# A change to a kernel

A Trainium2 kernel in raw Bass. Each change is traced through the code before it is run; then its result is given, and at the end why.

## The inputs

The reference program's inputs, by name, type and shape:

~~~text
x: float32 [1, 512, 512]
ctx_1024: float32 [1, 8192, 512]
itok_BxS_0_4095: int32 [1, 512]
itok_BxS2_1_4095: int32 [1, 8192]
L0_xattn_W_q: float32 [512, 512]
L0_xattn_b_q: float32 [512]
L0_xattn_W_kv: float32 [512, 1024]
L0_xattn_b_kv: float32 [1024]
L0_xattn_W_o: float32 [512, 512]
L0_xattn_b_o: float32 [512]
L0_attn_w_qkv: float32 [512, 1536]
L0_attn_w_o: float32 [512, 512]
L0_attn_log_scale: float32 [16]
L0_ffn_router_w: float32 [32, 512]
L0_ffn_router_bias: float32 [32]
L0_ffn_gate_w: float32 [32, 128, 512]
L0_ffn_up_w: float32 [32, 128, 512]
L0_ffn_down_w: float32 [32, 512, 128]
L0_ffn_sgate_w: float32 [512, 512]
L0_ffn_sup_w: float32 [512, 512]
L0_ffn_sdown_w: float32 [512, 512]
~~~

## The kernel

This version passes the check below. Parts that the changes do not touch are left out, as marked.

~~~python
import math
from contextlib import ExitStack
import concourse.bass as bass
from concourse import mybir
F32 = mybir.dt.float32
F32R = mybir.dt.float32r
I32 = mybir.dt.int32
ALU = mybir.AluOpType
ACT = mybir.ActivationFunctionType
AX = mybir.AxisListType.X
T = 512
D = 512
NKEY = 8192
NCH = 16
NE = 36
SCALE = 1.0 / math.sqrt(32.0)
EPS = 1e-5
MAGIC = 12582912.0
INV2PI = 0.15915494309189535
P2A = 6.28125
P2B = 0.0019350051879882812
P2C = 3.019915981956753e-07
HALF_PI = 1.5707963267948966
NEG = -1.0e30
class Engine:
    def __init__(self, e, sem):
        self.e, self.sem, self.n, self.seen = e, sem, 0, {}
    def wait(self, *marks):
        for m in marks:
            if m is None:
                continue
            if isinstance(m, list):
                self.wait(*m)
                continue
            sem, value = m
            if self.seen.get(id(sem), 0) < value:
                self.e.wait_ge(sem, value)
                self.seen[id(sem)] = value
    def sig(self, ins):
        self.n += 1
        ins.then_inc(self.sem, 1)
        return (self.sem, self.n)
    def last(self):
        return (self.sem, self.n) if self.n else None
class Lane:
    def __init__(self, sem):
        self.sem, self.n = sem, 0
    def dma(self, q, out, in_):
        out, in_ = (a.bitcast(F32) if a.dtype == F32R else a for a in (out, in_))
        q.e.dma_start(out, in_).then_inc(self.sem, 16)
        self.n += 16
        return (self.sem, self.n)
def build(nc, A, out):
    top = ExitStack()
    with top:
        def sem(name):
            return top.enter_context(nc.semaphore(name))
        PE = Engine(nc.tensor, sem("pe_done"))
        DV = Engine(nc.vector, sem("dve_done"))
        AC = Engine(nc.scalar, sem("act_done"))
        PL = Engine(nc.gpsimd, sem("pool_done"))
        SP = Engine(nc.sync, sem("sp_done"))
        lanes = []
        def lane(name):
            lanes.append(Lane(sem(name)))
            return lanes[-1]
        def stack():
            st = ExitStack()
            def sb(name, shape, dt=F32):
                return st.enter_context(nc.sbuf_tensor(name, shape, dt))
            return st, sb
        def barrier(but=()):
            marks = [x.last() for x in (PE, DV, AC, PL)] + [(l.sem, l.n) for l in lanes if l.n and l not in but]
            for x in (PE, DV, AC, PL, SP):
                x.wait(marks)
        def split(src, hi, lo, ready, free=None, lo_engine=None):
            AC.wait(ready, free)
            m = AC.sig(nc.scalar.copy(hi, src))
            x = lo_engine or DV
            x.wait(ready, free, m)
            return x.sig(x.e.tensor_tensor(lo, src, hi.bitcast(F32), ALU.subtract))
        def mm3(o, lh, ll, rh, rl, nk, first=True, last=True, between=None):
            for k in range(nk):
                for i, (a_, b_) in enumerate(((lh, rh), (lh, rl), (ll, rh))):
                    ins = nc.tensor.matmul(o, a_(k), b_(k), start=first and k + i == 0,
                                           stop=last and k == nk - 1 and i == 2)
                    if between and k + i < nk + 1:
                        between()
            return ins
        kscr = nc.dram_tensor("kscr", (4, NCH, 2, 128, 512), F32, kind="Internal").ap()
        vscr = nc.dram_tensor("vscr", (4, NCH, 128, 512), F32, kind="Internal").ap()
        cscr = nc.dram_tensor("cscr", (8, 2, 2, 16, 2, 512), F32, kind="Internal").ap()
        qscr = nc.dram_tensor("qscr", (4, 128, 4, 512), F32, kind="Internal").ap()
        wscr = nc.dram_tensor("wscr", (NE, 512), F32, kind="Internal").ap()
        PS = top.enter_context(nc.psum_tensor("PS", [128, 8, 512], F32))
# ... lines 96 to 99 left out
        X = sbp("X", [128, 4, 512])
# ... lines 101 to 104 left out
        hpi = sbp("hpi", [128, 1])
        l_c = lane("l_const")
        l_a = lane("l_a")
        l_b = lane("l_b")
        l_w = lane("l_w")
        t_const = l_c.dma(SP, ident[:, :], A["c_ident"])
        t_const = l_c.dma(SP, cst[:, :], A["cst"])
# ... lines 112 to 115 left out
        def warm(n, bank):
            for i in range(n):
                nc.tensor.matmul(PS[:, bank, 0:128], ident[:, :], ident[:, :], start=True, stop=True)
        def normalize(src, xn, t, ready):
            DV.wait(ready)
            m = DV.sig(nc.vector.bn_stats(st6[:, t, :], src[:, t, :]))
            DV.wait(m)
            m = DV.sig(nc.vector.bn_aggr(mv[:, t, :], st6[:, t, :]))
            AC.wait(m, t_eps)
            m = AC.sig(nc.scalar.activation(rstd[:, t:t + 1], mv[:, t, 1:2], ACT.Sqrt, bias=epst[:, 0:1]))
            DV.wait(m)
            m = DV.sig(nc.vector.reciprocal(rstd[:, t:t + 1], rstd[:, t:t + 1]))
            DV.wait(m)
            return DV.sig(nc.vector.tensor_scalar(xn[:, t, :], src[:, t, :], mv[:, t, 0:1], rstd[:, t:t + 1],
                                                  ALU.subtract, ALU.mult))
        def transpose_tile(xn, hT, lT, t, ready):
            PE.wait(ready, t_const)
            for c in range(4):
                ins = nc.tensor.transpose(PS[:, 4 + t, c * 128:(c + 1) * 128], xn[:, t, c * 128:(c + 1) * 128], ident[:, :])
            cols = slice(t * 128, (t + 1) * 128)
            return split(PS[:, 4 + t, :].rearrange("p (c n) -> p c n", c=4), hT[:, :, cols], lT[:, :, cols], PE.sig(ins))
        def transpose_split(blk, hT, lT, ready, free=None):
            PE.wait(ready, t_const, free)
            tr = []
            for c in range(4):
                for t in range(4):
                    ins = nc.tensor.transpose(PS[:, c, t * 128:(t + 1) * 128], blk(t, c), ident[:, :])
                tr.append(PE.sig(ins))
            done = []
            for c in range(4):
                done.append(split(PS[:, c, :], hT[:, c, :], lT[:, c, :], tr[c], free))
            return done
        cross, sbc = stack()
        nm = sbc("nm", [128, 16, 4])
        R = [sbc(f"R{i}", [128, 4, 512], F32R) for i in range(4)]
# ... lines 151 to 153 left out
        Wl = sbt("Wl", [128, 4, 1024], F32R)
        khd = [sbt(f"khd{i}", [128, 4, 768], F32R) for i in range(2)]
        kh = [x_[:, :, 0:512] for x_ in khd]
        kl = sbt("kl", [128, 4, 512], F32R)
        qe = sbt("qe", [128, 4, 512])
        s1, sb1 = stack()
        mpart = sb1("mpart", [128, 16, 4, NCH])
        qh = sb1("qh", [128, 4, 512], F32R)
        ql = sb1("ql", [128, 4, 512], F32R)
        rel = [sb1(f"rel{i}", [128, 2, 2, 256]) for i in range(2)]
        l_q = lane("l_q")
        def write_parts(q, ln, parts, first=0):
            for i, p_ in enumerate(parts):
                m_ = ln.dma(q, qscr[first + i], p_[:, :, :])
            return m_
        def Qs(p_, ix, cols=slice(0, 512)):
            x_ = (Wh, Wl)[ix // 8]
            o_ = ix % 8 * 512
            return x_[p_, o_ // 1024, o_ % 1024 + cols.start:o_ % 1024 + cols.stop]
        s1b, sbx = stack()
        y = [sbx(f"y{i}", [128, 4, 512]) for i in range(1)]
        yh, yl = R[0:2], R[2:4]
        kr = [sbx(f"kr{i}", [128, 4, 512]) for i in range(2)]
        ks, vo = cs2[:, 0, :, :], [cs2[:, 1, :, :]]
        cs = [sbx(f"cs{i}", [128, 2, 512]) for i in range(2)]
        ang = sbx("ang", [128, 1536])
        nn = sbx("nn", [128, 1536])
        cosv = sbx("cosv", [128, 1536])
        sinv = sbx("sinv", [128, 1536])
        wq, wk, wv, xn, qsw = y[0], vo[0], kr[1], ks, ks
        xh, xl, wqh, wql = yh[1], yl[1], kh[1], kl
        posi = sinv[:, :].bitcast(I32)
        l_wv = lane("l_wv")
        wkv_ = A["wkv"].rearrange("(k p) n -> p k n", p=128)
        t_wq = l_w.dma(SP, wq[:, :, :], A["wq"].rearrange("(k p) n -> p k n", p=128))
# ... lines 189 to 192 left out
        tp = l_b.dma(AC, posi[:, 1024:1536], A["pos_q"].to_broadcast([128, 512]))
        t_wk = lane("l_wk").dma(SP, wk[:, :, :], wkv_[:, :, 0:512])
        t_wv = l_wv.dma(SP, wv[:, :, :], wkv_[:, :, 512:1024])
        AC.wait(t_wq)
        m = AC.sig(nc.scalar.copy(wqh[:, :, :], wq[:, :, :]))
        PL.wait(t_wq, m)
        t_wqs = PL.sig(nc.gpsimd.tensor_tensor(wql[:, :, :], wq[:, :, :], wqh[:, :, :].bitcast(F32), ALU.subtract))
        PE.wait(t_const)
        warm(22, 7)
        t_n = [normalize(X, xn, t, t_x) for t in range(4)]
        t_q = [transpose_tile(xn, xh, xl, t, t_n[t]) for t in range(4)]
        t_wks = split(wk[:, :, :], Wh[:, :, 0:512], Wl[:, :, 0:512], t_wk)
        t_wvs = split(wv[:, :, :], Wh[:, :, 512:1024], Wl[:, :, 512:1024], t_wv, None, PL)
        DV.wait(tp, t_const)
        m = DV.sig(nc.vector.tensor_copy(ang[:, :], posi))
        DV.wait(m)
        DV.sig(nc.vector.tensor_scalar(ang[:, 0:1024], ang[:, 0:1024], cst[:, 0:1], None, ALU.mult))
        m = DV.sig(nc.vector.tensor_scalar(ang[:, 1024:1536], ang[:, 1024:1536], cst[:, 3:4], None, ALU.mult))
        DV.wait(m)
        m = DV.sig(nc.vector.tensor_scalar(nn[:, :], ang[:, :], INV2PI, MAGIC, ALU.mult, ALU.add))
        DV.wait(m)
        m = DV.sig(nc.vector.tensor_scalar(nn[:, :], nn[:, :], MAGIC, None, ALU.subtract))
        for part in (P2A, P2B, P2C):
            DV.wait(m)
            m = DV.sig(nc.vector.scalar_tensor_tensor(ang[:, :], nn[:, :], -part, ang[:, :], ALU.mult, ALU.add))
        DV.wait(m)
        m = DV.sig(nc.vector.tensor_scalar(ang[:, :], ang[:, :], 3.1415925, -3.1415925, ALU.min, ALU.max))
        t_ang = m
        l_t = lane("l_table")
        l_y = lane("l_y")
        SP.wait(t_wqs)
        t_y0 = l_y.dma(SP, y[0][:, :, :], A["y"][0].rearrange("p (k n) -> p k n", k=4))
        t_y0s = split(y[0][:, :, :], yh[0][:, :, :], yl[0][:, :, :], t_y0, None, PL)
        PE.wait(t_q, t_wqs)
        ev = []
        for g in range(4):
# ... lines 229 to 231 left out
            AC.wait(t_qp)
            ev.append(AC.sig(nc.scalar.activation(qe[:, g, :], PS[:, 4 + g, :], ACT.Identity, bias=cst[:, 8 + g:9 + g])))
        def swap(q, ln, dst, src):
            for r in range(0, 128, 32):
                ln.dma(q, dst[r:r + 16, :, :], src[r + 16:r + 32, :, :])
                m_ = ln.dma(q, dst[r + 16:r + 32, :, :], src[r:r + 16, :, :])
            return m_
        AC.wait(t_ang)
        m = AC.sig(nc.scalar.activation(cosv[:, :], ang[:, :], ACT.Abs))
        AC.sig(nc.scalar.activation(sinv[:, :], ang[:, :], ACT.Sin))
        AC.wait(m, t_eps)
        t_cs = AC.sig(nc.scalar.activation(cosv[:, :], cosv[:, :], ACT.Sin, scale=-1.0, bias=hpi[:, 0:1]))
        DV.wait(t_cs)
        DV.sig(nc.vector.tensor_scalar(nn[:, 0:1024], sinv[:, 0:1024], -1.0, None, ALU.mult))
        t_sgn = DV.sig(nc.vector.tensor_scalar(nn[:, 1024:1536], sinv[:, 1024:1536], cst[:, 20:21], None, ALU.mult))
        SP.wait(t_y0s)
        t_y1 = l_y.dma(SP, y[0][:, :, :], A["y"][1].rearrange("p (k n) -> p k n", k=4))
        SP.wait(ev, t_q)
        t_sw = swap(SP, l_q, qsw, qe)
        SP.wait(t_cs, t_sgn)
        for s in range(2):
            for hf in range(2):
                for t, src in ((0, cosv), (1, nn if s == 0 else sinv)):
                    t_cscr = l_t.dma(SP, cscr[:, hf, s, :, t, :], src[:, hf * 512:(hf + 1) * 512])
        cosq, sinq = cosv[:, 1024:1536], nn[:, 1024:1536]
        DV.wait(ev, t_cs, t_sgn, t_sw)
        for g in range(4):
            a = DV.sig(nc.vector.tensor_tensor(qe[:, g, :], qe[:, g, :], cosq, ALU.mult))
            b = DV.sig(nc.vector.tensor_tensor(qsw[:, g, :], qsw[:, g, :], sinq, ALU.mult))
            DV.wait(a, b)
            t_qrot = DV.sig(nc.vector.tensor_tensor(qe[:, g, :], qe[:, g, :], qsw[:, g, :], ALU.add))
        def query_parts():
            t_qs = split(qe[:, :, :], qh[:, :, :], ql[:, :, :], t_qrot)
            SP.wait(t_qs)
            return t_qs, write_parts(SP, l_q, (qh, ql))
        l_cs = [lane(f"l_cs{i}") for i in range(2)]
        l_sw = lane("l_sw")
        l_ko = lane("l_ko")
        l_vo = lane("l_vo")
        yin, yhm, ylm, csm = {}, {}, {}, {}
        k_use, kh_out, kl_out, v_out, khm, khd_m, kl_m = {}, {}, {}, {}, {}, {}, {}
        kev, ropes, ropes_done = {}, {}, {}
        maxfree, cycle, half = [None] * 3, [0], {}
        bank = [0, ev[2:4]]
        k_use[-1] = t_qp
        slot, events = [0], {}
        def at_slot(n, fn, *a_):
            events.setdefault(n, []).append((fn, a_))
        def tick():
            for fn, a_ in events.pop(slot[0], []):
                fn(*a_)
            slot[0] += 1
        def load_y(c):
            if c < NCH:
                SP.wait(yhm.get(c - 1), ylm.get(c - 1))
                yin[c] = l_y.dma(SP, y[0][:, :, :], A["y"][c].rearrange("p (k n) -> p k n", k=4))
        def load_cs(c):
            if c < NCH:
                SP.wait(ropes_done.get(c - 2))
                for r in range(0, 128, 32):
                    csm[c] = l_cs[c % 2].dma(SP, cs[c % 2][r:r + 32, :, :],
                                             cscr[c // 2, c % 2].rearrange("s f t n -> (s f) t n"))
        def y_high(c, k):
            AC.wait(yin[c], k_use.get(c - 2))
            yhm[c] = AC.sig(nc.scalar.copy(yh[c % 2][:, k, :], y[0][:, k, :]))
        def y_low(c):
            PL.wait(yin[c], k_use.get(c - 2), yhm[c])
            ylm[c] = PL.sig(nc.gpsimd.tensor_tensor(yl[c % 2][:, :, :], y[0][:, :, :], yh[c % 2][:, :, :].bitcast(F32),
                                                    ALU.subtract))
            load_y(c + 1)
        def rope(c):
            SP.wait(kev[c], t_qrot, ropes_done.get(c - 1))
            t_sw = swap(SP, l_sw, ks, kr[c % 2])
            PL.wait(kev[c], csm[c])
            cosb = cs[c % 2][:, 0, :]
            sinb = cs[c % 2][:, 1, :]
            PL.wait(t_sw)
            ropes[c] = []
            for g in range(4):
                a = PL.sig(nc.gpsimd.tensor_tensor(kr[c % 2][:, g, :], kr[c % 2][:, g, :], cosb, ALU.mult))
                b_ = PL.sig(nc.gpsimd.tensor_tensor(ks[:, g, :], ks[:, g, :], sinb, ALU.mult))
                PL.wait(a, b_)
                ropes[c].append(PL.sig(nc.gpsimd.tensor_tensor(kr[c % 2][:, g, :], kr[c % 2][:, g, :], ks[:, g, :], ALU.add)))
            ropes_done[c] = ropes[c][3]
            load_cs(c + 2)
        def key_high(c, g):
            x_ = khd[c % 2]
            AC.wait(ropes[c][g], max_last.get(c - 2), kh_out.get(c - 2))
            khm[c, g] = AC.sig(nc.scalar.copy(x_[:, g, 0:512], kr[c % 2][:, g, :]))
            DV.wait(ropes[c][g], max_last.get(c - 2))
            khd_m[c, g] = DV.sig(nc.vector.tensor_tensor(x_[:, g, 512:768], kr[c % 2][:, g, 0:256], kr[c % 2][:, g, 256:512],
                                                         ALU.subtract))
        def key_low(c):
            PL.wait(khm[c, 3], kl_out.get(c - 1))
            kl_m[c] = PL.sig(nc.gpsimd.tensor_tensor(kl[:, :, :], kr[c % 2][:, :, :], kh[c % 2][:, :, :].bitcast(F32),
                                                     ALU.subtract))
            SP.wait(khm[c, 3])
            kh_out[c] = l_ko.dma(SP, kscr[:, c, 0].rearrange("g p n -> p g n"), kh[c % 2][:, :, :])
            SP.wait(kl_m[c])
            kl_out[c] = l_ko.dma(SP, kscr[:, c, 1].rearrange("g p n -> p g n"), kl[:, :, :])
        def score_pairs(c, g, qp, which, left, right):
            for t in range(2):
                qt = 2 * qp + t
                for hd in range(4):
                    rows = slice(32 * hd, 32 * hd + 32)
                    keys = slice(256, 512) if hd // 2 == which else slice(512, 768)
                    o = PS[:, 2 * (left if hd // 2 == which else right) + hd % 2, t * 256:(t + 1) * 256]
                    ins = nc.tensor.matmul(o, qh[rows, g, qt * 128:(qt + 1) * 128], khd[c % 2][rows, g, keys],
                                           start=True, stop=True)
            return PE.sig(ins)
        def relu(i, b, m):
            AC.wait(m)
            return AC.sig(nc.scalar.activation(rel[i][:, :, :, :],
                                               PS[:, 2 * b:2 * b + 2, :].rearrange("p j (t n) -> p j t n", t=2), ACT.Relu))
        def larger(c, g, qp, hp, i, b, *marks):
            DV.wait(*marks)
            for j in range(2):
                for t in range(2):
                    m = DV.sig(nc.vector.tensor_tensor_reduce(
                        out=rel[i][:, j, t, :], in0=PS[:, 2 * b + j, t * 256:(t + 1) * 256], in1=rel[i][:, j, t, :],
                        scale=1.0, scalar=NEG, op0=ALU.add, op1=ALU.max,
                        accum_out=mpart[:, 4 * (2 * hp + j) + g, 2 * qp + t, c:c + 1]))
            return m
        def maxima_1(c, i):
            g, qp = i // 2, i % 2
            r = [(cycle[0] + j) % 3 for j in range(3)]
            PE.wait(t_qsplit, khm[c, g], khd_m[c, g], maxfree[r[0]], maxfree[r[1]])
            m = score_pairs(c, g, qp, 0, r[0], r[1])
            half[c, i] = r, relu(0, r[1], m)
        def maxima_2(c, i):
            g, qp = i // 2, i % 2
            r, t_r = half.pop((c, i))
            cycle[0] += 1
            PE.wait(maxfree[r[2]], t_r)
            max_last[c] = m = score_pairs(c, g, qp, 1, r[1], r[2])
            maxfree[r[2]] = t_l = relu(1, r[2], m)
            maxfree[r[1]] = larger(c, g, qp, 1, 0, r[1], m, t_r)
            maxfree[r[0]] = larger(c, g, qp, 0, 1, r[0], t_l)
        max_last = {}
        kp = [kh[0], kl, kh[1]]
        vt = [qe[:, i, :].rearrange("p (j n) -> p j n", j=4) for i in range(3)]
        l_qs = lane("l_qs")
        l_k = [lane(f"l_k{i}") for i in range(3)]
        l_v = [lane(f"l_v{i}") for i in range(3)]
        NB = 4 * NCH
        kin, vin, qk_use, pv_use = {}, {}, {}, {}
        def load_k(n):
            if n >= NB:
                return
            g, c = n // NCH, n % NCH
            i = n % 3
            SP.wait(pv_use.get(n - 3), qk_use.get(n - 3))
            for row, part in ((0, 0), (32, 0), (64, 1)):
                kin[n] = l_k[i].dma(SP, kp[i][row:row + 32, :, :], kscr[g, c, part].rearrange("(h p) n -> p h n", h=4))
            vin[n] = l_v[i].dma(SP, vt[i], vscr[g, c].rearrange("p (j n) -> p j n", j=4))
        yin[1], yhm[0], ylm[0] = t_y1, t_y0s, t_y0s
        SP.wait(t_cscr)
        load_cs(0)
        load_cs(1)
        PE.wait(ev, t_wks, t_wvs)
        AC.wait(t_wks, t_wvs)
        def at(u, m, fn, *a_):
            at_slot(12 * u + m, fn, *a_)
        for c in range(NCH):
            if c + 1 < NCH:
                for k in range(4):
                    at(8 * c + k, 4, y_high, c + 1, k)
                at(8 * c + 3, 4, y_low, c + 1)
            at(8 * c + 3, 11, rope, c)
            for g in range(4):
                at(8 * c + 8 + g, 8, key_high, c, g)
            at(8 * c + 11, 11, key_low, c)
            for i in range(8):
                at(8 * c + 9 + i, 2, maxima_1, c, i)
                at(8 * c + 9 + i, 7, maxima_2, c, i)
        for c in range(NCH):
            kev[c] = []
            for u in range(8):
                b = bank[0] % 2
                bank[0] += 1
                PE.wait(yhm[c], ylm[c], bank[1][b])
                H, L = yh[c % 2], yl[c % 2]
                if u < 4:
                    ins = mm3(PS[:, 6 + b, :], lambda k: Wh[:, k, u * 128:(u + 1) * 128],
                              lambda k: Wl[:, k, u * 128:(u + 1) * 128], lambda k: H[:, k, :], lambda k: L[:, k, :], 4,
                              between=tick)
                else:
                    j = u - 4
                    ins = mm3(PS[:, 6 + b, :], lambda k: H[:, k, j * 128:(j + 1) * 128],
                              lambda k: L[:, k, j * 128:(j + 1) * 128], lambda k: Wh[:, k, 512:1024],
                              lambda k: Wl[:, k, 512:1024], 4, between=tick)
                m = PE.sig(ins)
                k_use[c] = m
                AC.wait(m)
                if u < 4:
                    AC.wait(kl_m.get(c - 2))
                    m = AC.sig(nc.scalar.activation(kr[c % 2][:, u, :], PS[:, 6 + b, :], ACT.Identity,
                                                    bias=cst[:, 12 + u:13 + u]))
                    kev[c].append(m)
                else:
                    AC.wait(v_out.get(c - 1))
                    m = AC.sig(nc.scalar.copy(vo[0][:, :, (u - 4) * 128:(u - 3) * 128],
                                              PS[:, 6 + b, :].rearrange("p (g n) -> p g n", g=4)))
                bank[1][b] = m
                if c == 0 and u == 3:
                    t_qsplit, t_qout = query_parts()
                tick()
            SP.wait(m)
            v_out[c] = l_vo.dma(SP, vscr[:, c].rearrange("g p n -> p g n"), vo[0][:, :, :])
        while events:
            tick()
        SP.wait(k_use[NCH - 1], t_qout, kl_out[NCH - 1], max_last[NCH - 2])
        for i, w_ in enumerate((0, 1, 0)):
            for j, x_ in enumerate((Wh, Wl)):
                t_qst = l_qs.dma(SP, x_[32 * i:32 * i + 32, :, :].rearrange("p a b -> p (a b)")
                                 .rearrange("p (h m) -> p h m", h=2),
                                 qscr[w_].rearrange("(j h p) g n -> p j h (g n)", j=2, h=2)[:, j])
        load_k(0)
        load_k(1)
        PL.wait(max_last[NCH - 2], kl_out[NCH - 1])
        for i in range(2):
            PL.sig(nc.gpsimd.memset(kp[i][96:97, :, :].bitcast(F32), 1.0))
        DV.wait(DV.last())
        t_nm = DV.sig(nc.vector.tensor_reduce(nm[:, :, :], mpart[:, :, :, :], AX, ALU.max, negate=True))
        barrier([l_qs] + l_k + l_v)
        s1b.close()
        s1.close()
        s2, sb2 = stack()
        nmT = sb2("nmT", [16, 512], F32R)
        P = [sb2(f"P{i}", [128, 4, 512]) for i in range(4)]
        acc = [[sb2(f"acc{g}{i}", [128, 4, 512]) for i in range(2)] for g in range(2)]
        rec = sb2("rec", [128, 512])
        on = [sb2(f"on{i}", [128, 512]) for i in range(2)]
        pr2 = sb2("pr2", [128, 512])
        tm2 = sb2("tm2", [128, 512])
        n2 = sb2("n2", [128, 512])
        ex = sb2("ex", [128, 4])
        for qt in range(4):
            ins = nc.tensor.transpose(PS[0:16, 0, qt * 128:(qt + 1) * 128], nm[:, :, qt], ident[:, :])
        m = PE.sig(ins)
        warm(18, 1)
        AC.wait(m)
        t_nmT = AC.sig(nc.scalar.copy(nmT[:, :], PS[0:16, 0, :]))
        t_k1 = PL.sig(nc.gpsimd.memset(kp[2][96:97, :, :].bitcast(F32), 1.0))
        SP.wait(t_nmT)
        for j, x_ in enumerate((Wh, Wl)):
            t_qmx = l_q.dma(SP, x_[96:97, :, :], nmT[8 * j:8 * j + 8, :])
        t_pos = l_a.dma(SP, n2[:, :], A["c_pos"].to_broadcast([128, 512]))
        t_wo = l_w.dma(SP, acc[1][0][:, :, :], A["wo_x"].rearrange("(k p) n -> p k n", p=128))
        t_ex = AC.sig(nc.scalar.activation(ex[:, :], cst[:, 4:8], ACT.Exp))
        PL.wait(t_pos, t_ex, t_k1)
        def pool(ins):
            m_ = PL.sig(ins)
            PL.wait(m_)
            return m_
        pool(nc.gpsimd.tensor_scalar(pr2[:, :], n2[:, :], cst[:, 2:3], None, ALU.mult))
        for g in range(4):
            a = cs2[:, 1, g, :]
            pool(nc.gpsimd.tensor_scalar(a, pr2[:, :], ex[:, g:g + 1], None, ALU.mult))
            pool(nc.gpsimd.tensor_scalar(n2[:, :], a, INV2PI, MAGIC, ALU.mult, ALU.add))
            pool(nc.gpsimd.tensor_scalar(n2[:, :], n2[:, :], MAGIC, None, ALU.subtract))
            for part in (P2A, P2B, P2C):
                pool(nc.gpsimd.tensor_scalar(tm2[:, :], n2[:, :], part, None, ALU.mult))
                pool(nc.gpsimd.tensor_tensor(a, a, tm2[:, :], ALU.subtract))
            t_ang2 = pool(nc.gpsimd.tensor_scalar(a, a, 3.1415925, -3.1415925, ALU.min, ALU.max))
        spfree = [t_nmT, None, None]
        npair = 0
        Pfree, expm, accm = {}, {}, {}
        O, DEN = PS[:, 6, :], PS[:, 7, :]
# ... lines 501 to 505 left out
        def on_pe(kt):
            return kt % 8 == 7
        def denominators(g):
            PE.wait(accm[64 * g + 62], accm[64 * g + 61])
            for i in range(2):
                for hd in range(4):
                    ins = nc.tensor.matmul(PS[32 * hd:32 * hd + 32, 7, :], ones[:, :], acc[g % 2][i][:, hd, :],
                                           start=False, stop=i == 1)
            accfree[g % 2] = final[g] = PE.sig(ins)
        def outputs(g):
# ... lines 516 to 519 left out
            o = on[g % 2]
            m_ = DV.sig(nc.vector.tensor_tensor(o[:, :], o[:, :], rec[:, :], ALU.mult))
            DV.wait(m_)
            m_ = DV.sig(nc.vector.tensor_scalar(o[:, :], o[:, :], cst[:, 16 + g:17 + g], None, ALU.add))
            DV.wait(m_)
            m_ = DV.sig(nc.vector.tensor_copy(R[0][:, g, :], o[:, :]))
            DV.wait(m_)
            return free, DV.sig(nc.vector.tensor_tensor(R[1][:, g, :], o[:, :], R[0][:, g, :].bitcast(F32), ALU.subtract))
        onm = {}
        def scores(p):
# ... lines 530 to 539 left out
            if j == 3:
                qk_use[n] = m
            AC.wait(m, Pfree.get(s - 4), accm.get(s - 4))
            expm[s, pr] = spfree[b] = AC.sig(nc.scalar.activation(
                P[s % 4][:, 2 * pr:2 * pr + 2, :], PS[:, 2 * b:2 * b + 2, :], ACT.Exp, scale=SCALE))
        def add_up(s):
# ... lines 546 to 555 left out
            else:
                DV.wait(accm[before])
                accm[s] = DV.sig(nc.vector.tensor_tensor(a[:, :, :], a[:, :, :], P[s % 4][:, :, :], ALU.add))
        def values(z):
            n, j = z // 4, z % 4
            g, kt = z // 64, z % 64
            PE.wait(vin[n], expm[z, 0], expm[z, 1])
            if kt == 0:
                PE.wait(onm.get(g - 1))
            for hd in range(4):
                ins = nc.tensor.matmul(PS[32 * hd:32 * hd + 32, 6, :], vt[n % 3][:, j, 32 * hd:32 * hd + 32],
# ... lines 567 to 582 left out
        for p in range(2 * total):
            scores(p)
            if p % 2:
                add_up(p // 2)
                queue.append(p // 2)
                if p // 2 == 8:
                    t_wos = split(acc[1][0][:, :, :], R[2][:, :, :], R[3][:, :, :], t_wo, None, PL)
            if p % 3 < 2:
                continue
# ... lines 592 to 610 left out
        W = [sbe(f"We{i}", [128, 1536]) for i in range(3)]
        l_e = [lane(f"l_e{i}") for i in range(3)]
        rw = sbe("rw", [128, 4, 32])
        rwh = sbe("rwh", [128, 4, 32], F32R)
# ... lines 615 to 618 left out
        QK = [[sbq(f"QK{i}{w_}", [128, 4, 512], F32R) for w_ in "hl"] for i in range(2)]
        def project(extra, xn, hT, lT, between=None):
            if extra is not None:
                for qt in range(4):
                    m_ = DV.sig(nc.vector.tensor_tensor(X[:, qt, :], X[:, qt, :], extra, ALU.add))
                DV.wait(m_)
            norm, done = [], []
            for qt in range(6):
                if qt < 4:
# ... lines 628 to 630 left out
                    DV.wait(PE_m)
                    m_ = DV.sig(nc.vector.tensor_tensor(X[:, qt, :], X[:, qt, :], PS[:, qt, :], ALU.add))
                    norm.append(normalize(X, xn, qt, m_))
                if qt >= 4:
                    warm(6, 7)
                if qt >= 2:
                    done.append(transpose_tile(xn, hT, lT, qt - 2, norm[qt - 2]))
            return done, PE_m
        sz, sbw = stack()
# ... lines 640 to 647 left out
        mkr = sbw("mkr", [128, 256], F32R)
        l_m = lane("l_m")
        mxz = [sbw(f"mxz{i}", [128, 4, 128]) for i in range(2)]
        nmz = [sbw(f"nmz{i}", [128, 512], F32R) for i in range(2)]
        sw, sbv = stack()
        w3h = [sbv(f"w3h{i}", [128, 4, 512], F32R) for i in range(2)] + [R[2]]
        w3l = [sbv(f"w3l{i}", [128, 4, 512], F32R) for i in range(2)] + [R[3]]
        t = l_c.dma(SP, bo, A["b_o"].to_broadcast([128, 512]))
        DV.wait(t)
        t_mask = l_m.dma(SP, mask, A["c_mask"])
        l_w3 = [lane(f"l_w3{i}") for i in range(3)]
        t_w3 = [l_w3[p_].dma(SP, w3[p_][:, :, :], A["w_qkv"].rearrange("(k p) n -> p k n", p=128)[:, :, p_ * 512:(p_ + 1) * 512])
                for p_ in range(3)]
        AC.wait(t_ang2)
        m = AC.sig(nc.scalar.activation(cs2[:, 0, :, :], cs2[:, 1, :, :], ACT.Abs))
        AC.wait(m, t_eps)
        AC.sig(nc.scalar.activation(cs2[:, 1, :, :], cs2[:, 1, :, :], ACT.Sin))
        t_sin = AC.sig(nc.scalar.activation(cs2[:, 0, :, :], cs2[:, 0, :, :], ACT.Sin, scale=-1.0, bias=hpi[:, 0:1]))
        def split_w3(p_, free=None):
            return split(w3[p_][:, :, :], w3h[p_][:, :, :], w3l[p_][:, :, :], t_w3[p_], free, PL)
        t_ws = [split_w3(0)]
        t_xT, t_used = project(bo, xn2, R[0], R[1])
        t_ws += [split_w3(1), split_w3(2, t_used)]
        DV.wait(t_sin)
        t_cs2 = DV.sig(nc.vector.tensor_scalar(cs2[:, 1, :, :], cs2[:, 1, :, :], cst[:, 20:21], None, ALU.mult))
        for i in range(2):
            t_mxz = PL.sig(nc.gpsimd.memset(mxz[i][:, :, :], 0.0))
        AC.wait(t_const)
        AC.sig(nc.scalar.copy(idr[:, :], ident[:, :]))
        AC.sig(nc.scalar.activation(onr[:, :], ident[:, :], ACT.Identity, scale=0.0, bias=1.0))
        AC.wait(t_mask)
        t_mkr = AC.sig(nc.scalar.copy(mkr[:, :], mask))
        evs, hl2, rot, hi = {}, {}, {}, {}
        halves = [(i + 16) % 32 for i in range(32)]
        def rotate(part, g):
            x, y_ = qk[part][:, g, :], xsw[part][:, g, :]
            DV.wait(evs[part][g], t_cs2, t_xT)
            a_ = DV.sig(nc.vector.stream_shuffle(y_, x, halves))
            DV.wait(a_)
            a_ = DV.sig(nc.vector.tensor_tensor(x, x, cs2[:, 0, g, :], ALU.mult))
            b_ = DV.sig(nc.vector.tensor_tensor(y_, y_, cs2[:, 1, g, :], ALU.mult))
            DV.wait(a_, b_)
            rot[part, g] = DV.sig(nc.vector.tensor_tensor(x, x, y_, ALU.add))
        def parts(part, g):
            AC.wait(rot[part, g])
            hi[part, g] = AC.sig(nc.scalar.copy(QK[part][0][:, g, :], qk[part][:, g, :]))
        def low_part(part, g):
            DV.wait(hi[part, g], rot[part, g])
            hl2[part, g] = DV.sig(nc.vector.tensor_tensor(QK[part][1][:, g, :], qk[part][:, g, :],
                                                          QK[part][0][:, g, :].bitcast(F32), ALU.subtract))
        rows = [slice(32 * hd, 32 * hd + 32) for hd in range(4)]
        mred, t_nmt, t_nmz, st_use = {}, {}, {}, {}
        pairfree = [None] * 4
        turn = [0]
        def row_maxima(g, qt, hp, b):
            w = 128 * (qt + 1)
            PE.wait(hi[0, g], hi[1, g], pairfree[b], t_mkr)
            for hd in (2 * hp, 2 * hp + 1):
                nc.tensor.matmul(PS[:, 2 * b + hd % 2, 0:w], QK[0][0][rows[hd], g, qt * 128:(qt + 1) * 128],
                                 QK[1][0][rows[hd], g, 0:w], start=True, stop=False)
            for hd in (2 * hp, 2 * hp + 1):
                ins = nc.tensor.matmul(PS[:, 2 * b + hd % 2, w - 128:w], idr[:, :], mkr[:, 0:128], start=False, stop=True)
            DV.wait(PE.sig(ins), t_nmt.get(g - 2), t_mxz)
            pairfree[b] = mred[g] = DV.sig(nc.vector.tensor_reduce(
                mxz[g % 2][:, qt, 64 * hp:64 * hp + 64:32], PS[:, 2 * b:2 * b + 2, 0:w], AX, ALU.max, negate=True))
        early = [(g, qt, hp) for g in range(2) for qt in (3, 2, 1, 0) for hp in range(2)]
        def between_values():
            if slots[0] >= 18 and slots[0] % 3 == 2 and early:
                row_maxima(*early.pop(0), turn[0] % 2)
                turn[0] += 1
            slots[0] += 1
        slots = [0]
        for part in range(3):
            PE.wait(t_ws[part], t_xT)
            evs[part] = []
            for u in range(4):
# ... lines 724 to 738 left out
                else:
                    ins = nc.scalar.copy((qk[1] if part == 1 else V2)[:, u, :], o)
                evs[part].append(AC.sig(ins))
                if part < 2:
                    rotate(part, u)
# ... lines 744 to 753 left out
        t_wo = l_w.dma(SP, qk[0][:, :, :], A["w_o"].rearrange("(k p) n -> p k n", p=128))
        l_r = lane("l_router")
        l_r.dma(SP, rw[:, :, :], A["router_w"].rearrange("(k p) n -> p k n", p=128))
        t_rw = l_r.dma(SP, rb[:, :], A["router_b"].to_broadcast([128, 32]))
# ... lines 758 to 766 left out
        def shifts(g):
            b = 2
            PE.wait(mred[g], pairfree[b])
            for qt in range(4):
                ins = nc.tensor.transpose(PS[:, 2 * b, qt * 128:(qt + 1) * 128], mxz[g % 2][:, qt, :], ident[:, :])
            t_nmt[g] = PE.sig(ins)
            AC.wait(t_nmt[g], st_use.get(g - 2))
            pairfree[b] = t_nmz[g] = AC.sig(nc.scalar.copy(nmz[g % 2][:, :], PS[:, 2 * b, :]))
        pfree, ex2, bursts = {}, {}, []
        def scores(g, j):
            n = len(bursts)
            bursts.append((g, j))
            w = 512 - 128 * j
            bs = (0, 1)
            PE.wait(t_nmz[g], hl2[0, g], hl2[1, g], pairfree[0], pairfree[1])
            o = [PS[:, 2 * bs[hd // 2] + hd % 2, 0:w] for hd in range(4)]
            for i, (kp_, qp_) in enumerate(((0, 0), (1, 0), (0, 1))):
                for hd in range(4):
                    nc.tensor.matmul(o[hd], QK[1][kp_][rows[hd], g, j * 128:(j + 1) * 128],
# ... lines 786 to 788 left out
            for hd in range(4):
                ins = nc.tensor.matmul(o[hd][:, 0:128], idr[:, :], mkr[:, 128:256], start=False, stop=True)
                if hd % 2:
                    st_use[g] = m = PE.sig(ins)
                    b = bs[hd // 2]
                    AC.wait(m, pfree.get(n - 3))
                    pairfree[b] = ex2[n] = AC.sig(nc.scalar.activation(
                        Pt[n % 3][:, hd - 1:hd + 1, 0:w], PS[:, 2 * b:2 * b + 2, 0:w], ACT.Exp))
        t_at, oc_free, t_wos = {}, {}, []
        def values(n):
            g, j = bursts[n]
            w = 512 - 128 * j
            PE.wait(ex2[n], oc_free.get(g - 1), pairfree[3])
            for hd in range(4):
                nc.tensor.matmul(PS[rows[hd], 6, 128 * j:512], V2[:, j, 128 * g + 32 * hd:128 * g + 32 * hd + 32],
# ... lines 804 to 808 left out
            if j == 3:
                AC.wait(m, t_at.get(g - 2))
                c_ = AC.sig(nc.scalar.copy(oc[g % 2][:, :], PS[:, 6, :]))
                DV.wait(m)
                r_ = DV.sig(nc.vector.reciprocal(rc[g % 2][:, :], PS[:, 7, :]))
                oc_free[g] = [c_, r_]
                DV.wait(c_, r_)
                m = DV.sig(nc.vector.tensor_tensor(oc[g % 2][:, :], oc[g % 2][:, :], rc[g % 2][:, :], ALU.mult))
                t_at[g] = split(oc[g % 2][:, :], R[0][:, g, :], R[1][:, g, :], m)
        for i, x_ in enumerate(early):
            row_maxima(*x_, i % 4 if i < len(early) - 4 else i % 3)
        shifts(0)
        late = {g: [(g + 2, qt, hp) for qt in (0, 1, 2, 3) for hp in range(2)] for g in range(2)}
        for g in range(4):
            for j in range(4):
# ... lines 824 to 833 left out
                if g == 2:
                    t_wos.append(split(qk[0][:, j, :], R[2][:, j, :], R[3][:, j, :], t_wo, t_v, PL))
            if g == 2:
                t_rws = split(rw[:, :, :], rwh[:, :, :], rwl[:, :, :], t_rw)
# ... lines 838 to 859 left out
        hl_ = [sbm(f"hl{i}", [128, 512], F32R) for i in range(2)]
        l_wb = [lane(f"l_wb{i}") for i in range(3)]
        win, wbin, es, dn, hm, sgm, um = {}, {}, {}, {}, {}, {}, {}
        def load_e(e):
            if e >= NE:
                return
            SP.wait(es.get(e - 3))
            win[e] = l_e[e % 3].dma(SP, W[e % 3][:, :], A["w_e"][e])
        def load_wb(e):
            if e >= NE:
                return
            SP.wait(hm.get(e - 3))
            wbin[e] = l_wb[e % 3].dma(SP, wb[e % 3][:, :], wscr[e:e + 1, :].to_broadcast([128, 512]))
        def split_e(e):
            if e < NE:
                es[e] = split(W[e % 3][:, :], Eh[e % 4][:, :], El[e % 4][:, :], win[e], dn.get(e - 4), PL)
        for e in range(3):
            win[e] = (l_e[e].sem, l_e[e].n)
        t_wT0 = PL.sig(nc.gpsimd.memset(wT[:, :], 1.0))
        PE.wait(t_rws, t_xT)
        m = PE.sig(mm3(PS[0:32, 0, :], lambda k: rwh[:, k, :], lambda k: rwl[:, k, :],
# ... lines 881 to 890 left out
        for t in range(4):
            m = DV.sig(nc.vector.tensor_tensor(lg[:, t, :], PS[:, 1, t * 32:(t + 1) * 32], rb[:, :], ALU.add))
        DV.wait(m)
        m = DV.sig(nc.vector.tensor_reduce(col[:, :, 0], lg[:, :, :], AX, ALU.max, negate=True))
# ... lines 895 to 901 left out
        for t in range(4):
            m = DV.sig(nc.vector.tensor_scalar(sc[:, t, :], sc[:, t, :], col[:, t, 2:3], None, ALU.mult))
        DV.wait(m)
        for t in range(4):
            m = DV.sig(nc.vector.max(m8[:, t, :], sc[:, t, :]))
        DV.wait(m)
        m = DV.sig(nc.vector.tensor_reduce(col[:, :, 3], m8[:, :, 0:4], AX, ALU.add))
        DV.wait(m)
        m = DV.sig(nc.vector.tensor_scalar(col[:, :, 3], col[:, :, 3], 1e-12, None, ALU.max))
# ... lines 911 to 924 left out
        def weights_out():
            PE.wait(t_rp)
            for t in range(4):
                ins = nc.tensor.transpose(PS[0:32, 0, t * 128:(t + 1) * 128], rp[:, t, :], ident[:, :])
            m = PE.sig(ins)
            AC.wait(m, t_wT0)
            m = AC.sig(nc.scalar.copy(wT[0:32, :], PS[0:32, 0, :]))
            SP.wait(m)
            t_ws = l_c.dma(SP, wscr, wT[:, :])
            return t_ws
        PE.wait(t_xT)
        def weigh(e):
            x = hf_[e % 2][:, :]
            DV.wait(um[e], wbin[e])
            m_ = DV.sig(nc.vector.tensor_tensor(x, x, wb[e % 3][:, :], ALU.mult))
            hm[e] = split(x, hh[e % 2][:, :], hl_[e % 2][:, :], m_, dn.get(e - 2))
        for e in range(NE + 2):
            if e < NE:
                if e >= 1:
                    split_e(e + 1)
                H, L = Eh[e % 4], El[e % 4]
                PE.wait(es[e])
                marks = []
                for i in range(2):
                    PE.wait(um.get(e - 2))
                    ins = mm3(PS[:, 4 + 2 * (e % 2) + i, :],
                              lambda k: H[:, i * 512 + k * 128:i * 512 + (k + 1) * 128],
# ... lines 952 to 958 left out
                G, U = PS[:, 4 + 2 * (e % 2), :], PS[:, 5 + 2 * (e % 2), :]
                AC.wait(marks[0], hm.get(e - 2))
                sgm[e] = AC.sig(nc.scalar.activation(sg[e % 2][:, :], G, ACT.Silu))
                DV.wait(sgm[e], marks[1], hm.get(e - 2))
                um[e] = DV.sig(nc.vector.tensor_tensor(hf_[e % 2][:, :], sg[e % 2][:, :], U, ALU.mult))
                load_e(e + 3)
# ... lines 965 to 967 left out
            if e >= 2:
                z = e - 2
                PE.wait(hm[z])
                H, L = Eh[z % 4][:, 1024:1536], El[z % 4][:, 1024:1536]
# ... lines 972 to 982 left out
        SP.wait([(l.sem, l.n) for l in lanes if l.n])
# ... lines 984 to 987 left out
INV_FREQ = None
def kernel(**inputs):
# ... lines 990 to 993 left out
    I = {k: np.asarray(v) for k, v in inputs.items()}
# ... lines 995 to 1044 left out
    for name, a in ar.items():
        a = np.ascontiguousarray(a)
        feed["in_" + name] = a
        A[name] = nc.dram_tensor("in_" + name, a.shape, _mybir.dt.from_np(a.dtype), kind="ExternalInput").ap()
    out = nc.dram_tensor("out_0", (1, 512, 512), _mybir.dt.float32, kind="ExternalOutput").ap()
# ... lines 1050 to 1053 left out
~~~

## The check

Each version is built for the chip and then run in the instruction-level simulator with its race detector on. The run must end, and the outputs must be finite and agree with the reference within bounds. A version can fail by a data race, a semaphore race, a deadlock, NaN or inf, wrong values, a read of memory that it has not written, or a refusal by the build. The simulator fills memory that was never written with NaN and refuses most reads of bytes that still belong to an earlier tile.

## Change 1, to the kernel above

~~~diff
--- before.py
+++ after.py
@@ -265,12 +265,13 @@
             SP.wait(t_qs)
             return t_qs, write_parts(SP, l_q, (qh, ql))
         l_cs = [lane(f"l_cs{i}") for i in range(2)]
-        l_sw = lane("l_sw")
         l_ko = lane("l_ko")
+        l_lo = lane("l_lo")
         l_vo = lane("l_vo")
         yin, yhm, ylm, csm = {}, {}, {}, {}
         k_use, kh_out, kl_out, v_out, khm, khd_m, kl_m = {}, {}, {}, {}, {}, {}, {}
-        kev, ropes, ropes_done = {}, {}, {}
+        kev, ropes = {}, {}
+        halves = [(i + 16) % 32 for i in range(32)]
         maxfree, cycle, half = [None] * 3, [0], {}
         bank = [0, ev[2:4]]
         k_use[-1] = t_qp
@@ -287,7 +288,7 @@
                 yin[c] = l_y.dma(SP, y[0][:, :, :], A["y"][c].rearrange("p (k n) -> p k n", k=4))
         def load_cs(c):
             if c < NCH:
-                SP.wait(ropes_done.get(c - 2))
+                SP.wait(ropes.get((c - 2, 3)))
                 for r in range(0, 128, 32):
                     csm[c] = l_cs[c % 2].dma(SP, cs[c % 2][r:r + 32, :, :],
                                              cscr[c // 2, c % 2].rearrange("s f t n -> (s f) t n"))
@@ -299,28 +300,23 @@
             ylm[c] = PL.sig(nc.gpsimd.tensor_tensor(yl[c % 2][:, :, :], y[0][:, :, :], yh[c % 2][:, :, :].bitcast(F32),
                                                     ALU.subtract))
             load_y(c + 1)
-        def rope(c):
-            SP.wait(kev[c], t_qrot, ropes_done.get(c - 1))
-            t_sw = swap(SP, l_sw, ks, kr[c % 2])
-            PL.wait(kev[c], csm[c])
-            cosb = cs[c % 2][:, 0, :]
-            sinb = cs[c % 2][:, 1, :]
-            PL.wait(t_sw)
-            ropes[c] = []
-            for g in range(4):
-                a = PL.sig(nc.gpsimd.tensor_tensor(kr[c % 2][:, g, :], kr[c % 2][:, g, :], cosb, ALU.mult))
-                b_ = PL.sig(nc.gpsimd.tensor_tensor(ks[:, g, :], ks[:, g, :], sinb, ALU.mult))
-                PL.wait(a, b_)
-                ropes[c].append(PL.sig(nc.gpsimd.tensor_tensor(kr[c % 2][:, g, :], kr[c % 2][:, g, :], ks[:, g, :], ALU.add)))
-            ropes_done[c] = ropes[c][3]
-            load_cs(c + 2)
+        def rope(c, g):
+            x, z, ct = kr[c % 2][:, g, :], ks[:, g, :], cs[c % 2]
+            DV.wait(kev[c][g], t_qrot, ropes.get((c - 1, g)))
+            m = DV.sig(nc.vector.stream_shuffle(z, x, halves))
+            PL.wait(m, csm[c])
+            a = PL.sig(nc.gpsimd.tensor_tensor(x, x, ct[:, 0, :], ALU.mult))
+            b_ = PL.sig(nc.gpsimd.tensor_tensor(z, z, ct[:, 1, :], ALU.mult))
+            PL.wait(a, b_)
+            ropes[c, g] = PL.sig(nc.gpsimd.tensor_tensor(x, x, z, ALU.add))
+            PL.wait(ropes[c, g], max_last.get(c - 2))
+            khd_m[c, g] = PL.sig(nc.gpsimd.tensor_tensor(khd[c % 2][:, g, 512:768], x[:, 0:256], x[:, 256:512], ALU.subtract))
+            if g == 3:
+                load_cs(c + 2)
         def key_high(c, g):
             x_ = khd[c % 2]
-            AC.wait(ropes[c][g], max_last.get(c - 2), kh_out.get(c - 2))
+            AC.wait(ropes[c, g], max_last.get(c - 2), kh_out.get(c - 2))
             khm[c, g] = AC.sig(nc.scalar.copy(x_[:, g, 0:512], kr[c % 2][:, g, :]))
-            DV.wait(ropes[c][g], max_last.get(c - 2))
-            khd_m[c, g] = DV.sig(nc.vector.tensor_tensor(x_[:, g, 512:768], kr[c % 2][:, g, 0:256], kr[c % 2][:, g, 256:512],
-                                                         ALU.subtract))
         def key_low(c):
             PL.wait(khm[c, 3], kl_out.get(c - 1))
             kl_m[c] = PL.sig(nc.gpsimd.tensor_tensor(kl[:, :, :], kr[c % 2][:, :, :], kh[c % 2][:, :, :].bitcast(F32),
@@ -328,7 +324,7 @@
             SP.wait(khm[c, 3])
             kh_out[c] = l_ko.dma(SP, kscr[:, c, 0].rearrange("g p n -> p g n"), kh[c % 2][:, :, :])
             SP.wait(kl_m[c])
-            kl_out[c] = l_ko.dma(SP, kscr[:, c, 1].rearrange("g p n -> p g n"), kl[:, :, :])
+            kl_out[c] = l_lo.dma(SP, kscr[:, c, 1].rearrange("g p n -> p g n"), kl[:, :, :])
         def score_pairs(c, g, qp, which, left, right):
             for t in range(2):
                 qt = 2 * qp + t
@@ -394,16 +390,16 @@
             at_slot(12 * u + m, fn, *a_)
         for c in range(NCH):
             if c + 1 < NCH:
-                for k in range(4):
-                    at(8 * c + k, 4, y_high, c + 1, k)
-                at(8 * c + 3, 4, y_low, c + 1)
-            at(8 * c + 3, 11, rope, c)
+                for k, (u, m) in enumerate(((0, 9), (1, 4), (1, 9), (2, 4))):
+                    at(8 * c + u, m, y_high, c + 1, k)
+                at(8 * c + 2, 4, y_low, c + 1)
             for g in range(4):
-                at(8 * c + 8 + g, 8, key_high, c, g)
-            at(8 * c + 11, 11, key_low, c)
+                at(8 * c + g + 1, 10, rope, c, g)
+                at(8 * c + g + 5, 4, key_high, c, g)
+            at(8 * c + 8, 5, key_low, c)
             for i in range(8):
-                at(8 * c + 9 + i, 2, maxima_1, c, i)
-                at(8 * c + 9 + i, 7, maxima_2, c, i)
+                at(8 * c + 6 + i, 2, maxima_1, c, i)
+                at(8 * c + 6 + i, 7, maxima_2, c, i)
         for c in range(NCH):
             kev[c] = []
             for u in range(8):
@@ -440,7 +436,7 @@
             v_out[c] = l_vo.dma(SP, vscr[:, c].rearrange("g p n -> p g n"), vo[0][:, :, :])
         while events:
             tick()
-        SP.wait(k_use[NCH - 1], t_qout, kl_out[NCH - 1], max_last[NCH - 2])
+        SP.wait(k_use[NCH - 1], t_qout, kh_out[NCH - 1], kl_out[NCH - 1], v_out[NCH - 1], max_last[NCH - 2])
         for i, w_ in enumerate((0, 1, 0)):
             for j, x_ in enumerate((Wh, Wl)):
                 t_qst = l_qs.dma(SP, x_[32 * i:32 * i + 32, :, :].rearrange("p a b -> p (a b)")
@@ -448,7 +444,7 @@
                                  qscr[w_].rearrange("(j h p) g n -> p j h (g n)", j=2, h=2)[:, j])
         load_k(0)
         load_k(1)
-        PL.wait(max_last[NCH - 2], kl_out[NCH - 1])
+        PL.wait(max_last[NCH - 2], kh_out[NCH - 2], kl_out[NCH - 1])
         for i in range(2):
             PL.sig(nc.gpsimd.memset(kp[i][96:97, :, :].bitcast(F32), 1.0))
         DV.wait(DV.last())
@@ -678,7 +674,6 @@
         AC.wait(t_mask)
         t_mkr = AC.sig(nc.scalar.copy(mkr[:, :], mask))
         evs, hl2, rot, hi = {}, {}, {}, {}
-        halves = [(i + 16) % 32 for i in range(32)]
         def rotate(part, g):
             x, y_ = qk[part][:, g, :], xsw[part][:, g, :]
             DV.wait(evs[part][g], t_cs2, t_xT)
~~~

### Trace

1. The diff, in order.
 - Lane `l_sw` goes and `l_lo` comes, so the semaphore count is unchanged. `ropes_done` goes. `halves` is defined earlier.
 - `load_cs` waits on `ropes.get((c - 2, 3))`.
 - `rope(c, g)` replaces `rope(c)`: a DVE `stream_shuffle` kr to ks, then Pool products and sum, then the khd columns 512:768 on Pool.
 - `key_high` loses its DVE subtract.
 - `kl_out` moves to `l_lo`.
 - The slots of `y_high`, `y_low`, `rope`, `key_high`, `key_low` and the maxima change.
 - The SP and Pool waits at the end of the phase change, and the later `halves` line goes.

2. Slot arithmetic. `mm3` with nk=4 calls `between` when k+i < 5: 3+3+3+2 = 11 ticks, plus one `tick()` after evacuation, so 12 per unit. Slot 12u+m with m=10 is the last tick inside unit u, and m=11 follows the evacuation.

3. Does every mark exist in Python when it is read?
 - `rope(c, g)` runs in unit 8c+g+1 at m=10. `kev[c][g]` was appended at the end of unit 8c+g. For c=0, g=0 that is unit 1 against unit 0; for c=15, g=3 it is unit 124 against 123.
 - `key_high(c, g)` at 8c+g+5, m=4 follows `ropes[c, g]`.
 - `key_low(c)` at 8c+8, m=5 follows `khm[c, 3]` at 8c+8, m=4.
 - `maxima_1(c, 0)` at 8c+6, m=2 follows `khm[c, 0]` at 8c+5; i=6 at 8c+12 follows g=3 at 8c+8.
 - `t_qsplit` is set at unit 3, before unit 6.
 All are present.

4. Can a `.get` return a partial mark?
 - `max_last[c-2]` gets its last value at unit 8(c-2)+13 = 8c-3, m=7, before `rope(c, 0)` at 8c+1.
 - `kh_out[c-2]` is set at 8c-8, before 8c+5.
 - `kl_m[c-2]` is set at 8c-8, before the first kr evacuation of c at 8c.
 - `k_use[c-1]` is final before `y_high(c+1, 0)` at 8c, m=9.
 - In slot (8c+2, 4) the k=3 `y_high` is appended before `y_low`, so `yhm` is the last one.
 Every mark is final. Maxima of c-1 end at 8c+5 and those of c begin at 8c+6, so the three-pair rotation of banks 0 to 5 is unbroken.

5. Deadlock? Every wait names a mark emitted earlier in one global order, and each queue follows that order, so no cycle can form. This includes the new DVE to Pool to ScalarE chain.

6. kr hazards.
 - ScalarE writes kr[c%2][:, g], and the shuffle waits on `kev[c][g]`. Pool waits on `m`, the shuffle, before its in-place product, so write-after-read is covered.
 - The sum waits on a and b_, and the subtract waits on `ropes[c, g]`.
 - Reuse at c+2: `AC.wait(kl_m.get(c - 2))`. Every Pool instruction that touches kr counts on the one Pool semaphore, and `kl_m` has a higher count than all four `khd_m`, so the count covers them. The shuffle is covered through Pool's wait. The ScalarE copies are covered because `kl_m` waits `khm[c, 3]`.

7. ks hazards. The next shuffle into ks[:, g] waits on `ropes.get((c - 1, g))`, the Pool sum that read it. For c=0, ks is `qsw`. Its last reader is the DVE add behind `t_qrot`, which is waited on, and the DMA fill was waited as `t_sw` before that. ks also held `xn`; SP waited `t_q` before filling it. The Trainium skill's VectorE page warns that the DRAIN does not make same-engine read-after-write safe; here explicit waits stand at each such point.

8. khd columns 512:768, now from Pool. PE readers of c-2 are covered by `max_last.get(c - 2)`. The alias `wqh` is kh[1], columns 0:512 only, so it does not overlap. `maxima_1` waits on both `khm` and `khd_m`. kh[1] and kl were read by the query matmuls: ScalarE waited `t_qp`, and Pool reaches kl through `khm[0, 3]`.

9. Operands. The shuffle takes fp32 [128, 512] with the same 32-entry mask and engine as `rotate`; it replaces 16-row swaps inside each 32-row group, and (i+16)%32 gives exactly those rows. Pool touches only SBUF, and its float32r output has the form used for kl. All starts are partition 0, so the two-quadrant hang does not arise.

10. cs tables. `load_cs(c+2)` is emitted after `ropes[c, 3]`, whose count covers all products of c. Each lane's next four DMAs follow that mark, so waits on `csm[c]` precede the new increments.

11. Semaphores of the two output lanes. `kh_out[c]` is 16(c+1) on `l_ko`. ScalarE waits for 16(c-1) at `key_high(c)`, while `kh_out[c-1]`, issued near 8c, may be in flight. Can that increment meet the wait? The Trainium skill's DMA page says HWDGE completion is not FIFO and that two in-flight DMAs on one semaphore can fill the count, so on silicon the suspicion stands.
 In the old code Pool waited for `kl_out[c-1]` = 32c while `kh_out[c]` could be issued by SP after only `khm[c, 3]`: the same overlap, same queue, same lane. The check accepted it, which is evidence about the detector, not a proof of order. The new kh-with-kh overlap is of that kind. kl on its own lane is cleaner: `kl_out[c]` is issued after `kl_m[c]`, which waited `kl_out[c-1]`. A residue of risk remains on `l_ko`.

12. Phase end. SP waits on `kh_out[15]`, `kl_out[15]` and `v_out[15]` before reading kscr and vscr, which the split lanes require. `load_k(0)` fills kh[0], covered by `max_last[14]` and the waits above; `load_k(1)` fills kl, covered by `kl_out[15]`. Pool's memset of row 96 in kh[0] waits `kh_out[14]`, again possibly beside `kh_out[15]`, as in step 11. `barrier` takes in `l_lo` through `lanes`.

13. y buffers. `load_y(c+2)` waits `yhm[c+1]` and `ylm[c+1]`, set one line earlier. yh[(c+1)%2] waits `k_use[c-1]`; for c=0 that is `t_qp`, the reader of xh and xl.

14. Weighing. No stale mark, missing write or cycle was found. The riskiest new access is Pool's early write of khd columns 512:768, closed by `PL.wait(ropes[c, g], max_last.get(c - 2))` with the mark final at 8c-3. The remaining doubt is the shared `l_ko` count, a kind of overlap the earlier version already carried. The forecast is a pass, with a semaphore race as the alternative.

Verdict before the run: it passes the check (chance of passing: 80 in 100).

### Result

The version passed the check. It also gave the right result on a Trainium2 chip.

## Why change 1 passed

A near version failed with a semaphore race:

~~~text
SemaphoreRace: SP (I-1102) increments semaphore 116:l_ko from 32 to 48 and is not ordered after Pool (I-1100)'s wait for it >= 32, which can be met by SP (I-628) (incremented it to 16), SP (I-630) (incremented it to 32) and also by SP (I-630) (incremented it to 32) and this update: on hardware the wait may pass after either.
~~~

From that version to this one:

~~~diff
--- before.py
+++ after.py
@@ -267,4 +267,5 @@
         l_cs = [lane(f"l_cs{i}") for i in range(2)]
         l_ko = lane("l_ko")
+        l_lo = lane("l_lo")
         l_vo = lane("l_vo")
         yin, yhm, ylm, csm = {}, {}, {}, {}
@@ -324,5 +325,5 @@
             kh_out[c] = l_ko.dma(SP, kscr[:, c, 0].rearrange("g p n -> p g n"), kh[c % 2][:, :, :])
             SP.wait(kl_m[c])
-            kl_out[c] = l_ko.dma(SP, kscr[:, c, 1].rearrange("g p n -> p g n"), kl[:, :, :])
+            kl_out[c] = l_lo.dma(SP, kscr[:, c, 1].rearrange("g p n -> p g n"), kl[:, :, :])
         def score_pairs(c, g, qp, which, left, right):
             for t in range(2):
@@ -436,5 +437,5 @@
         while events:
             tick()
-        SP.wait(k_use[NCH - 1], t_qout, kl_out[NCH - 1], max_last[NCH - 2])
+        SP.wait(k_use[NCH - 1], t_qout, kh_out[NCH - 1], kl_out[NCH - 1], v_out[NCH - 1], max_last[NCH - 2])
         for i, w_ in enumerate((0, 1, 0)):
             for j, x_ in enumerate((Wh, Wl)):
@@ -444,5 +445,5 @@
         load_k(0)
         load_k(1)
-        PL.wait(max_last[NCH - 2], kl_out[NCH - 1])
+        PL.wait(max_last[NCH - 2], kh_out[NCH - 2], kl_out[NCH - 1])
         for i in range(2):
             PL.sig(nc.gpsimd.memset(kp[i][96:97, :, :].bitcast(F32), 1.0))
~~~

The place most open to breaking is the count Pool waits for before it overwrites `kl`: `PL.wait(khm[c, 3], kl_out.get(c - 1))`. Here that mark lies on `l_lo`. The next increment there follows `SP.wait(kl_m[c])`, and `kl_m[c]` comes after Pool's wait, so no later DMA can meet it.

In the near version both outputs used `l_ko`: `kh_out[0]` is 16, `kl_out[0]` 32, `kh_out[1]` 48. SP issued the last after only `SP.wait(khm[c, 3])`, beside Pool's wait for 32. That fits the message's 32 to 48. The rule, from the message and the Trainium skill's DMA page: a wait must not be one that can be met by the increments it counted and also, in place of some of them, by a later DMA's increments that are ordered neither after the wait nor after the increments it counted.

The original kernel had the shared lane too. Its `swap` DMAs were issued on SP behind `kl_out[c-1]`, and `khm[c, 3]` depended on `t_sw` through `ropes`. Likely the checker took the increments of `kl_out[c-1]` as ordered before that completion, and so before the increments of `kh_out[c]`; `stream_shuffle` removed it. The skill page says HWDGE completion is not FIFO per issuing engine, so such an order cannot be assumed for every pair of DMAs.

The checker also accepts ScalarE's wait on `kh_out[c-2]`; the printed code does not settle why. With split lanes, the final SP wait names `kh_out[NCH - 1]` too.

The trace in hindsight. Steps 11 and 12 decided it, but only in part: step 11 called kl on its own lane "cleaner" and named its closing chain without seeing that with one shared lane the wait would race.

Step 11 is false in "the same overlap". In the old code `khm[c, 3]` depended on eight `swap` DMAs issued behind `kl_out[c-1]`; after the change it depends on none. Step 14 repeats this with "a kind of overlap the earlier version already carried", and its riskiest access was not the one that mattered.

Step 12 is false in "which the split lanes require": `v_out[15]` lies on `l_vo`, which the split did not touch. Of the two marks that the diff adds to the SP wait, only `kh_out[15]` has to do with the split.

Step 13 is false in "set one line earlier" for `yhm[c+1]`: `y_high` sets it; only `ylm[c+1]` is set there.

The pass settles that the checker accepts the `l_ko` waits. One right chip result proves no order between the kh DMAs. Steps 8 and 13 take `t_qp` as the mark of the query matmuls, which is set in left-out lines; the steps on the output lanes rested on none.

To carry over. When DMAs on a queue are replaced by engine instructions, check each semaphore shared by two output streams: whether a later increment, once behind those DMAs' completion, can now be issued beside another engine's wait for a lower count without being ordered after the increments that the wait counts.
